# A change to a kernel

A Trainium2 kernel in raw Bass. Each change is traced through the code before it is run; then its result is given, and at the end why.

## The inputs

From the reference program:

~~~python
kernel_name = 'mk_macaron_d1_jaxref_r8_f244ec'
_drawn_inputs = setup_inputs
def setup_inputs(seed: int=0):
    np.random.seed(seed)
    _w = jnp.asarray
    def _L0_attn_setup():
        import jax, jax.numpy as jnp
        import numpy as np
        B, T, D, P, ALPHA, PR = (4, 512, 128, 64, 4, 64)
        key = jax.random.key(seed)
        ks = jax.random.split(key, 9)
        g = lambda k, shape, scale: jax.random.normal(k, shape, jnp.float32) * scale
        return {'x': jax.random.normal(ks[0], (B, T, D), jnp.float32), 'W_toP': g(ks[1], (D, P), D ** (-0.5)), 'W_U': g(ks[2], (D, P, ALPHA), D ** (-0.5)), 'W_F': g(ks[3], (D, P), D ** (-0.5)), 'W_V': g(ks[4], (P, ALPHA), 1.0), 'W_lam': g(ks[5], (P, PR), P ** (-0.5)), 'B_mat': g(ks[6], (P, PR), P ** (-0.5)), 'C_mat': g(ks[7], (PR, P), PR ** (-0.5)), 'W_fromP': g(ks[8], (P, D), P ** (-0.5))}
    _L0_attn_in = _L0_attn_setup()
    def _L0_ffn_setup():
        import jax, jax.numpy as jnp
        import numpy as np
        HIDDEN = 128
        NUM_EXPERTS = 8
        TOP_K = 2
        B, S = (2, 256)
        key = jax.random.key(seed)
        k1, k2, k3, k4, k5 = jax.random.split(key, 5)
        d, dff, E = (HIDDEN, 4 * HIDDEN, NUM_EXPERTS)
        x = jax.random.normal(k1, (B, S, d), dtype=jnp.float32)
        W1 = jax.random.normal(k2, (E, d, dff), dtype=jnp.float32) * (1.0 / np.sqrt(d))
        b1 = jax.random.normal(k3, (E, dff), dtype=jnp.float32) * 0.01
        W2 = jax.random.normal(k4, (E, dff, d), dtype=jnp.float32) * (1.0 / np.sqrt(dff))
        b2 = jax.random.normal(k5, (E, d), dtype=jnp.float32) * 0.01
        return {'x': x, 'W1': W1, 'b1': b1, 'W2': W2, 'b2': b2}
    _L0_ffn_in = _L0_ffn_setup()
    _d = {'L0_attn_x': _L0_attn_in['x'], 'L0_attn_W_toP': _L0_attn_in['W_toP'], 'L0_attn_W_U': _L0_attn_in['W_U'], 'L0_attn_W_F': _L0_attn_in['W_F'], 'L0_attn_W_V': _L0_attn_in['W_V'], 'L0_attn_W_lam': _L0_attn_in['W_lam'], 'L0_attn_B_mat': _L0_attn_in['B_mat'], 'L0_attn_C_mat': _L0_attn_in['C_mat'], 'L0_attn_W_fromP': _L0_attn_in['W_fromP'], 'L0_ffn_W1': _L0_ffn_in['W1'], 'L0_ffn_b1': _L0_ffn_in['b1'], 'L0_ffn_W2': _L0_ffn_in['W2'], 'L0_ffn_b2': _L0_ffn_in['b2']}
    _x0 = _d['L0_attn_x']
    _d['L0_attn_x'] = jax.random.normal(jax.random.fold_in(jax.random.key(seed), 1), (16, 512, 128), dtype=_x0.dtype)
    del _x0
    return _d
def setup_inputs(seed=0):
    import zlib
    import numpy as np
    out = dict(_drawn_inputs(seed))
    spreads = {}
    factors = {'L0_ffn_b1': 8.0, 'L0_ffn_b2': 8.0}
    for name, (base, spread) in spreads.items():
        noise = np.random.default_rng([zlib.crc32(name.encode()), seed]).standard_normal(out[name].shape)
        drawn = base * np.exp(spread * noise) if base else spread * noise
        out[name] = jnp.asarray(drawn.astype(out[name].dtype))
    for name, factor in factors.items():
        out[name] = (out[name] * factor).astype(out[name].dtype)
    return out
~~~

## The kernel

This version passes the check below. Parts that the changes do not touch are left out, as marked.

~~~python
from contextlib import ExitStack
import concourse.bass as bass
from concourse import mybir
F32, F16, I32 = mybir.dt.float32, mybir.dt.float16, mybir.dt.int32
ALU = mybir.AluOpType
ACT = mybir.ActivationFunctionType
AX = mybir.AxisListType
PE_E, ACT_E, DVE_E = mybir.EngineType.PE, mybir.EngineType.Activation, mybir.EngineType.DVE
P = 128
EPS = 1e-5
def macaron_kernel(nc, x, W_toP, W_U, W_F, W_V, W_lam, B_mat, C_mat, W_fromP, W1, b1, W2, b2, out):
    B, T, D = x.shape
    E, _, DFF = W1.shape
    R = W_lam.shape[1]
    NA = W_U.shape[2]
    N = B * T
    NT = N // P
    FT = 256
    SUB = FT // P
    NJ = N // FT + E - 1
    NB = NJ * SUB
    CH = DFF // P
    RW = D + 2
    SLOTS = 4
    AHEAD, BEHIND = 3, 2
    XC = 8
    NX = NT // XC
    NPAIR = B // 2
    BY_DVE = 5
    GRP = 16
    WS = CH * 2 * P
# ... lines 32 to 35 left out
    with ExitStack() as ctx:
        def sb(name, shape, dt=F32):
            return ctx.enter_context(nc.sbuf_tensor(name, shape, dt))
        def sem(name):
            return ctx.enter_context(nc.semaphore(name))
        rows = nc.dram_tensor("rows", [N + 1, RW], F32, kind="Internal").ap()
        x1d = nc.dram_tensor("x1d", [N, D], F32, kind="Internal").ap()
        rows_t = rows[1:N + 1, :].rearrange("(t p) d -> p t d", p=P)
        x1_t = x1d.rearrange("(t p) d -> p t d", p=P)
        ps = ctx.enter_context(nc.psum_tensor("ps", [P, 8, 512], F32))
        H = [ps[:, 2 * e:2 * e + 2, :].rearrange("p a (b n) -> p (a b) n", n=FT) for e in range(2)]
        Y = [ps[:, 4 + k, :].rearrange("p (s n) -> p s n", s=SUB) for k in range(2)]
        XTP = ps[:, 6, 0:FT]
        X = sb("X", [P, NT, RW])
        bn = sb("bn", [P, NT, 6])
# ... lines 51 to 59 left out
        fold1 = sb("fold1", [P, P])
        diag2 = sb("diag2", [P, P])
        minus16 = sb("minus16", [P, P], F16)
        b2r = sb("b2r", [P, E, D])
        b2t = sb("b2t", [P, E, D])
        onehot_b = sb("onehot_b", [P, NT // GRP, P, GRP], F16)
        onehot_a = sb("onehot_a", [P, NT // GRP, NB, GRP], F16)
        iota_rep = sb("iota_rep", [P, P, GRP], F16)
# ... lines 68 to 72 left out
        scl = scl_i[:].bitcast(F32)
        sbit = sb("sbit", [P, 3], I32)
        ident = sb("ident", [P, P])
# ... lines 76 to 104 left out
        tcmp = sb("tcmp", [P, NJ + 1, E])
        tcls = sb("tcls", [P, NJ + 1])
        tcl1 = sb("tcl1", [P, NJ + 1])
        tabf = sb("tabf", [P, 3, NJ + 1])
        tab_w = sb("tab_w", [P, NJ + 1, 2], I32)
        tab_b2 = sb("tab_b2", [P, NJ + 1], I32)
        l_a = sb("l_a", [P, NT])
# ... lines 112 to 117 left out
        G = [sb(f"G{k}", [P, SUB, RW]) for k in range(SLOTS)]
# ... lines 119 to 121 left out
        hhi = [[sb(f"hhi{k}{e}", [P, CH, FT], F16) for e in range(2)] for k in range(2)]
        hlo = [[sb(f"hlo{k}{e}", [P, CH, FT], F16) for e in range(2)] for k in range(2)]
        O = [sb(f"O{k}", [P, SUB, D]) for k in range(SLOTS)]
# ... lines 125 to 141 left out
        XN = [pool2[:, k * XC * D:(k + 1) * XC * D].rearrange("p (t d) -> p t d", d=D) for k in range(2)]
        NXT = 3
        pool3 = onehot_b[:].rearrange("p g n t -> p (g n t)").bitcast(F32)
        XT = [z.rearrange("p (h t) -> p h t", h=2) for z in (
            pool2[:, 2 * XC * D:3 * XC * D], pool2[:, 3 * XC * D:4 * XC * D], pool3[:, 0:XC * D])]
        FG = pool1[:, 0:T]
        UU, LAM, SS = ([pool1[:, (1 + 2 * i + k) * T:(2 + 2 * i + k) * T] for k in range(2)] for i in range(3))
        x_in = [sem(f"x_in{c}") for c in range(NX)]
        x1_in = [sem(f"x1_in{c}") for c in range(NX)]
        w_in = [sem(f"w_in{i}") for i in range(4)]
# ... lines 152 to 161 left out
        scale_ready = sem("scale_ready")
# ... lines 163 to 168 left out
        w_rest = sem("w_rest")
        w_lo = sem("w_lo")
        b2_sum = sem("b2_sum")
        b2_ready = sem("b2_ready")
        att_pool = sem("att_pool")
        att_t = sem("att_t")
        att_ts = sem("att_ts")
        att_m = sem("att_m")
# ... lines 177 to 191 left out
        table_ready = sem("table_ready")
# ... lines 193 to 197 left out
        h_ready = [sem(f"h_ready{e}") for e in range(2)]
        hi_done = [sem(f"hi_done{e}") for e in range(2)]
        lo_done = [sem(f"lo_done{e}") for e in range(2)]
        res_done = sem("res_done")
        y_ready = sem("y_ready")
        y_half = sem("y_half")
        o_ready = sem("o_ready")
        scat = [sem(f"scat{k}") for k in range(SLOTS)]
        mxn0 = sem("mxn0")
# ... lines 207 to 218 left out
        def of_slot(k):
            return (NJ - k + SLOTS - 1) // SLOTS
        class Tile:
            def __init__(self, r, j):
                self.r, self.j = r, j
                self.k, self.slot = j % 2, j % SLOTS
            def __add__(self, n):
                return Tile(self.r, self.j + n)
            def done(self):
                return self.r * NJ + self.j + 1
            def moved(self):
                return 16 * SUB * (self.r * of_slot(self.slot) + self.j // SLOTS + 1)
            def valid(self):
                return 0 <= self.j < NJ
        def table(engine, tab, width, top):
            def load(j):
                _, vals = nc.values_load_multi_w_load_instructions(
                    tab[0:1, j * width:(j + 1) * width], engines=[engine], min_val=0, max_val=top,
                    skip_runtime_bounds_check_because="the table is worked out from classes clamped to 0 .. E - 1")
                return vals
            return load
        tok_pool = (1, 3)
        def fused(v, link, out, tmp, in0, scalar, in1, op0, op1):
            if v is nc.vector:
                return v.scalar_tensor_tensor(out=out, in0=in0, scalar=scalar, in1=in1, op0=op0, op1=op1)
            link(v.tensor_scalar(tmp, in0, scalar, None, op0))
            return v.tensor_tensor(out, tmp, in1, op1)
# ... lines 246 to 264 left out
        def class_sum(v, link, t0, n):
            s = slice(t0, t0 + n)
            link(v.tensor_tensor(l_a[:, s], X[:, s, 0], X[:, s, 1], ALU.add))
            link(v.tensor_tensor(l_b[:, s], l_a[:, s], l_m[:, s], ALU.subtract))
            return v.tensor_tensor(cls_s[:, s], l_b[:, s], l_y[:, s], ALU.mult)
        def chain(eng, step_done):
            count = [0]
            def link(ins, tiles=None):
                count[0] += 1
                ins.then_inc(step_done, 1)
                if tiles:
                    tiles.pop(0)()
                eng.wait_ge(step_done, count[0])
            return link
        @block.sync
        def _(sp):
            for c in range(NX):
                sp.dma_start(X[:, c * XC:(c + 1) * XC, 0:D], x_t[:, c * XC:(c + 1) * XC, :]).then_inc(x_in[c], 16)
            sp.wait_ge(x_in[NX // 2], 16)
            sp.dma_start(w1r[:], W1.rearrange("e d f -> d e f")).then_inc(w_in[0], 16)
            sp.dma_start(w2r[:], W2.rearrange("e (c p) d -> p e c d", p=P)).then_inc(w_in[2], 16)
            sp.dma_start(b2r[:], b2.rearrange("e d -> (e d)")[None, :].to_broadcast([P, E * D]).rearrange(
                "p (e d) -> p e d", e=E)).then_inc(w_in[3], 16)
            sp.wait_ge(const_dve, 1)
            sp.dma_start(rows[0:1, :], zeros[0:1, 0:RW]).then_inc(zero_row, 16)
            sp.wait_ge(stats_ready, 1)
            for g in range(2):
                s = slice(g * NT // 2, (g + 1) * NT // 2)
                sp.dma_start(rows_t[:, s, :], X[:, s, :]).then_inc(rows_out[0], 16)
            sp.wait_ge(b1_lo, 1)
            for half, src in enumerate((b1h, b1l)):
                sp.dma_start(w1s[P - 1:P, :, half * DFF:(half + 1) * DFF], src[:]).then_inc(b1_in, 16)
            sp.wait_ge(rows_out[0], 32)
            for k in range(SLOTS):
                sp.wait_ge(scat[k], 16 * SUB * of_slot(k))
            for c in range(NX):
                sp.dma_start(X[:, c * XC:(c + 1) * XC, 0:D], x1_t[:, c * XC:(c + 1) * XC, :]).then_inc(x1_in[c], 16)
            for g in range(NPAIR // 2):
                sp.wait_ge(ln3_ready[g], 1)
                s = slice(2 * g * XC, 2 * (g + 1) * XC)
                sp.dma_start(rows_t[:, s, :], X[:, s, :]).then_inc(rows_out[1], 16)
            sp.wait_ge(rows_out[1], 16 * NPAIR // 2)
            for k in range(SLOTS):
                sp.wait_ge(scat[k], 2 * 16 * SUB * of_slot(k))
        @block.gpsimd
        def _(pool):
# ... lines 311 to 334 left out
            g.tensor_copy(wB[:, 0:R], wf[:]).then_inc(att_pool, 1)
            def exponent(col, bound):
                link(g.tensor_scalar(sbit[:, col], bound.bitcast(I32), 2.0 ** -23, 60.0, ALU.mult, ALU.max))
                link(g.tensor_scalar(sbit[:, col], sbit[:, col], -0.5, (156.0 + 254.0) / 2 - 0.25, ALU.mult, ALU.add))
            def power(col):
                return g.tensor_scalar(scl_i[:, col], sbit[:, col], 2.0 ** 23, None, ALU.mult)
            c1, c2, c3 = slice(0, 1), slice(1, 2), slice(2, 3)
            pool.wait_ge(sum_in, 1)
            link(g.tensor_scalar(sums[:, c2], sums[:, c2], 4.0, None, ALU.mult))
            link(g.tensor_scalar(sums[:, c1], sums[:, c1], 4.0 * D, None, ALU.mult))
            link(g.tensor_tensor(sums[:, c1], sums[:, c1], sums[:, c2], ALU.add))
            exponent(c1, sums[:, c1])
            power(c1).then_inc(scale_ready, 1)
            pool.wait_ge(b1_hi, 2)
            g.tensor_tensor(b1l[:], b1f[:], b1h[:], ALU.subtract).then_inc(b1_lo, 1)
            pool.wait_ge(sum_in, 2)
            exponent(c2, sums[:, c3])
            power(c2).then_inc(scale_ready, 1)
            link(g.tensor_tensor(sbit[:, c3], sbit[:, c1], sbit[:, c2], ALU.add))
            link(g.tensor_scalar(sbit[:, c3], sbit[:, c3], -1.0, 3.0 * 127.0 - 2.0, ALU.mult, ALU.add))
            power(c3).then_inc(scale_ready, 1)
            pool.wait_ge(w_in[3], 16)
            g.tensor_tensor(b2t[:, 0:E - 1, :], b2r[:, 0:E - 1, :], b2r[:, 1:E, :], ALU.add)
            g.tensor_tensor(b2t[:, E - 1, :], b2r[:, E - 1, :], b2r[:, 0, :], ALU.add).then_inc(b2_sum, 1)
            def middle():
                for g3 in range(NPAIR // 2 - 1):
                    pool.wait_ge(bn3_done, g3 + 1)
                    link(moments(g, link, 2 * g3 * XC, 2 * XC))
                    class_sum(g, link, 2 * g3 * XC, 2 * XC).then_inc(ln3_ready[g3], 1)
            for r in range(2):
                if r == 1:
                    middle()
                for k in range(tok_pool[r]):
                    pool.wait_ge(sel_a, sum(tok_pool[:r]) + k + 1)
                    g.tensor_tensor(onehot_a[:, k], onehot_a[:, k], tokid[:, None, k * GRP:(k + 1) * GRP].to_broadcast(
                        [P, NB, GRP]), ALU.mult).then_inc(tok_by[0], 1)
                dst = x1d if r == 0 else out.rearrange("b t d -> (b t) d")
                def gather(tile, idx):
                    for s in range(SUB):
                        nc.gpsimd.indirect_dma_start(
                            out=G[tile.slot][:, s, :], out_offset=None, in_=rows,
                            in_offset=bass.IndirectOffsetOnAxis(ap=idx[:, s:s + 1], axis=0)).then_inc(gath[tile.slot], 16)
                def scatter(tile, idx):
                    for s in range(SUB):
                        nc.gpsimd.indirect_dma_start(
                            out=dst, out_offset=bass.IndirectOffsetOnAxis(ap=idx[:, SUB + s:SUB + s + 1], axis=0),
                            in_=O[tile.slot][:, s, :], in_offset=None,
                            bounds_check=N - 1, oob_is_err=False).then_inc(scat[tile.slot], 16)
                pool.wait_ge(route_ready, 1 + r)
                pool.wait_ge(rows_out[r], 32 if r == 0 else 16 * (NPAIR // 2))
                pool.wait_ge(zero_row, 16)
                for m in range(AHEAD):
                    gather(Tile(r, m), places[:, m, :])
                pool.wait_ge(back_ready, 1 + r)
                for j in range(NJ + BEHIND):
                    tile, idx = Tile(r, j), places[:, j + AHEAD, :]
                    if j + AHEAD < NJ:
                        if j >= 1:
                            pool.wait_ge(res_done, (tile + -1).done())
                        gather(tile + AHEAD, idx)
                    if j >= BEHIND:
                        pool.wait_ge(o_ready, (tile + -BEHIND).done())
                        scatter(tile + -BEHIND, idx)
        @block.scalar
        def _(act):
            nc.scalar.dma_start(b1r[:], b1).then_inc(w_in[1], 16)
            nc.scalar.dma_start(wtop[:], W_toP).then_inc(a_in, 16)
            nc.scalar.dma_start(wu[:], W_U).then_inc(a_in, 16)
# ... lines 403 to 413 left out
            nc.scalar.activation(iota_rep[:], iota_f[:].rearrange("p (n a) -> p n a", a=1).to_broadcast([P, P, GRP]),
                                 ACT.Copy).then_inc(iota_ready, 1)
            act.wait_ge(att_t, 1)
            nc.scalar.activation(wtT[:], ps[0:R, 5, 0:P], ACT.Copy)
# ... lines 418 to 439 left out
            act.wait_ge(sum_pe, 2)
            nc.scalar.activation(sums[:, 2:3], ps[:, 6, 2:3], ACT.Copy).then_inc(sum_in, 1)
            def half_of(i, lo):
                e = i % E
                if i < E:
                    return w1s[0:P - 1, e, lo * DFF:(lo + 1) * DFF], ps[0:P - 1, 2 + i % 4, :]
                return w2s[:, e, :, lo * P:(lo + 1) * P], ps[:, 2 + i % 4, :].rearrange("p (c d) -> p c d", d=D)
            def w_high(i):
                act.wait_ge(w_full, i + 1)
                dst, src = half_of(i, 0)
                nc.scalar.activation(dst, src, ACT.Copy).then_inc(w_hi, 1)
            def w_low(i):
                act.wait_ge(w_rest, i + 1)
                dst, src = half_of(i, 1)
                nc.scalar.activation(dst, src, ACT.Copy).then_inc(w_lo, 1)
            w_high(0)
            for i in range(1, 2 * E):
                if i == E - 1:
                    act.wait_ge(scale_ready, 2)
                    nc.scalar.activation(diag2[:], ident[:], ACT.Identity, scale=scl[:, 1:2]).then_inc(diag_ready, 1)
                w_high(i)
                w_low(i - 1)
            w_low(2 * E - 1)
            act.wait_ge(b2_sum, 1)
            nc.scalar.activation(b2t[:], b2t[:], ACT.Copy, scale=0.25).then_inc(b2_ready, 1)
            def ffn(r):
                def high(tile, e):
                    act.wait_ge(h_ready[e], tile.done())
                    if tile.j >= 2:
                        act.wait_ge(y_ready, (tile + -2).done())
                    nc.scalar.activation(hhi[tile.k][e][:], H[e], ACT.Relu).then_inc(hi_done[e], 1)
                def x_high(tile):
                    act.wait_ge(xt_ready, tile.done())
                    if tile.j >= 2:
                        act.wait_ge(h_ready[1], (tile + -2).done())
                    nc.scalar.activation(xhi[tile.k][:], XTP, ACT.Copy).then_inc(xhi_ready, 1)
                def normalise(tile):
                    act.wait_ge(gath[tile.slot], tile.moved())
                    if tile.j >= 1:
                        act.wait_ge(xt_ready, (tile + -1).done())
                    for s in range(SUB):
                        g = G[tile.slot]
                        ins = nc.scalar.activation(xn[:, s, 0:D - 1], g[:, s, 0:D - 1], ACT.Identity,
                                                   bias=g[:, s, D:D + 1], scale=g[:, s, D + 1:D + 2])
                    ins.then_inc(xn_ready, 1)
                normalise(Tile(r, 0))
                x_high(Tile(r, 0))
                normalise(Tile(r, 1))
                for j in range(NJ):
                    tile = Tile(r, j)
                    high(tile, 0)
                    if j + 1 < NJ:
                        x_high(tile + 1)
                    if j + 2 < NJ:
                        normalise(tile + 2)
                    high(tile, 1)
            ffn(0)
            def evac(q):
                act.wait_ge(mxt, q + 1)
                if q >= NXT:
                    act.wait_ge(mout, 2 * (q - NXT + 1))
                nc.scalar.activation(XT[q % NXT][:], ps[:, 0:2, :], ACT.Copy).then_inc(mev, 1)
            def norm(q, h):
                act.wait_ge(ln2_ready[q // 2], 1)
                if q >= 2:
                    act.wait_ge(mxt, q - 1)
                for u in range(h * XC // 2 if q else BY_DVE, (h + 1) * XC // 2):
                    t = q * XC + u
                    ins = nc.scalar.activation(XN[q % 2][:, u, :], X[:, t, 0:D], ACT.Identity,
                                               bias=X[:, t, D:D + 1], scale=X[:, t, D + 1:D + 2])
                ins.then_inc(mxn, 1)
# ... lines 511 to 534 left out
        def _(pe):
# ... lines 536 to 544 left out
            def warm(n, bank=0):
                for _ in range(n):
                    nc.tensor.matmul(ps[:, bank, :], ones16[:], ones_row[:], start=True, stop=True)
            sort_warm = (30, 6, 6, 0)
            def w_times(i):
                e = i % E
                if i == 0:
                    pe.wait_ge(att_w, 1)
                    pe.wait_ge(diag_ready, 1)
                if i == E:
                    pe.wait_ge(diag_ready, 2)
                if i >= 4:
                    pe.wait_ge(w_lo, i - 3)
                src = w1r[:, e, :] if i < E else w2r[:, e].rearrange("p c d -> p (c d)")
                nc.tensor.matmul(ps[:, 2 + i % 4, :], (fold1 if i < E else diag2)[:], src, start=True, stop=False,
                                 skip_group_check=True).then_inc(w_full, 1)
            def w_less(i):
                e = i % E
                pe.wait_ge(w_hi, i + 1)
                k, src = (P - 1, w1s[0:P - 1, e, 0:DFF]) if i < E else (P, w2s[:, e, :, 0:P])
                nc.tensor.matmul(ps[:, 2 + i % 4, :], minus16[0:k, :], src, start=False, stop=True,
                                 skip_group_check=True).then_inc(w_rest, 1)
            def sort(r):
                pe.wait_ge(oh_ready, r + 1)
                o = oh[:].rearrange("p e t -> p (e t)")
                nc.tensor.matmul(ps[:, 0, :], upper16[:], o, start=True, stop=True)
                nc.tensor.matmul(ps[:, 1, :], ones16[:], o, start=True, stop=True).then_inc(rank_ready, 1)
                if r == 0:
                    pe.wait_ge(sq_done, 1)
                    nc.tensor.matmul(ps[:, 6, 0:2], ones[:], sq[:, 0:2], start=True, stop=True).then_inc(sum_pe, 1)
                    w_times(0)
                    w_times(1)
                    pe.wait_ge(sq_done, 2)
                    nc.tensor.matmul(ps[:, 6, 2:3], ones[:], sq[:, 2:3], start=True, stop=True,
                                     skip_group_check=True).then_inc(sum_pe, 1)
                    w_times(2)
                    w_less(0)
                    w_times(3)
                    w_less(1)
                    w_less(2)
                for t in range(NT):
                    g, u = t // GRP, t % GRP
                    if u == 0 and r == 0:
                        for i in range(4 + 2 * g, 6 + 2 * g):
                            w_times(i)
                            w_less(i - 1)
                    if u == 0 and r == 1:
                        warm(sort_warm[g], 4)
                    if u == 0:
                        pe.wait_ge(sel_b, r * (NT // GRP) + g + 1)
                        if g < tok_pool[r]:
                            pe.wait_ge(tok_by[0], sum(tok_pool[:r]) + g + 1)
                        else:
                            pe.wait_ge(tok_by[1], r * (NT // GRP) + g + 1 - sum(tok_pool[:r + 1]))
                    ins = nc.tensor.matmul(ps[:, 7, g * NB:(g + 1) * NB], onehot_b[:, g, :, u], onehot_a[:, g, :, u],
                                           start=(t == 0), stop=(t == NT - 1), skip_group_check=True)
                ins.then_inc(perm_ready, 1)
            def ffn(r):
                load, held = table(PE_E, tab_w[:].rearrange("p j e -> p (j e)"), 2, (E - 1) * WS), {}
                w1v = w1s[:].rearrange("p e f -> p (e f)")
                w2v = w2s[:].rearrange("p e c f -> p (e c f)")
                def layer1(tile, e):
                    pe.wait_ge(xlo_ready, tile.done())
                    if tile.j >= 1:
                        pe.wait_ge(lo_done[e], (tile + -1).done())
                    for c in range(CH):
                        hi = w1v[:, bass.ds(held[tile.j][e] + c * P, P)]
                        lo = w1v[:, bass.ds(held[tile.j][e] + DFF + c * P, P)]
                        o = H[e][:, c, :]
                        nc.tensor.matmul(o, hi, xhi[tile.k][:], start=True, stop=False)
                        nc.tensor.matmul(o, hi, xlo[tile.k][:], start=False, stop=False)
                        ins = nc.tensor.matmul(o, lo, xhi[tile.k][:], start=False, stop=True)
                    ins.then_inc(h_ready[e], 1)
                def layer2(tile, e):
                    pe.wait_ge(lo_done[e], tile.done())
                    if e == 0 and tile.j >= 2:
                        pe.wait_ge(o_ready, (tile + -2).done())
                    for c in range(CH):
                        w = w2v[:, bass.ds(held[tile.j][e] + c * 2 * P, 2 * P)]
                        wh = w2v[:, bass.ds(held[tile.j][e] + c * 2 * P, P)]
                        for s in range(SUB):
                            tok = slice(s * P, (s + 1) * P)
                            first = e == 0 and c == 0 and s == 0
                            nc.tensor.matmul(Y[tile.k][:, s, :], hhi[tile.k][e][:, c, tok], w,
                                             start=first, stop=False, skip_group_check=True)
                            ins = nc.tensor.matmul(Y[tile.k][:, s, 0:P], hlo[tile.k][e][:, c, tok], wh, start=False,
                                                   stop=(e == 1 and c == CH - 1), skip_group_check=True)
                    if e == 1:
                        ins.then_inc(y_ready, 1)
                def step(tile):
                    now, nxt, was = tile.valid(), (tile + 1).valid(), tile.j >= 1
                    early = tile.j == NJ - 1
                    if now:
                        layer1(tile, 0)
                    if nxt:
                        pe.wait_ge(xn_ready, (tile + 1).done())
                        if tile.j >= 0:
                            pe.wait_ge(xlo_ready, tile.done())
                        for s in range(SUB):
                            ins = nc.tensor.transpose(XTP[:, s * P:(s + 1) * P], xn[:, s, :], ident[:])
                        ins.then_inc(xt_ready, 1)
                    if tile.j == -1:
                        warm(5)
                    if early:
                        layer1(tile, 1)
                    if was:
                        layer2(tile + -1, 0)
                    if now and not early:
                        layer1(tile, 1)
                    if was:
                        layer2(tile + -1, 1)
                pe.wait_ge(table_ready, 1 + r)
                for j in range(-1, NJ + 1):
                    if 0 <= j < NJ:
                        held[j] = load(j)
                    step(Tile(r, j))
                    held.pop(j - 1, None)
            sort(0)
            for i in range(12, 2 * E):
                w_times(i)
                w_less(i - 1)
            w_less(2 * E - 1)
            pe.wait_ge(w_lo, 2 * E)
            pe.wait_ge(b1_in, 32)
            warm(8)
            ffn(0)
            def xpose(q):
                if q == 0:
                    pe.wait_ge(mxn0, 1)
                pe.wait_ge(mxn, 2 * q + 1)
                if q >= 1:
                    pe.wait_ge(mev, q)
                for u in range(XC):
                    ins = nc.tensor.transpose(ps[:, u // 4, (u % 4) * P:(u % 4 + 1) * P], XN[q % 2][:, u, :], ident[:])
                ins.then_inc(mxt, 1)
            def outp(q, h):
                pe.wait_ge(mscan, q + 1)
                if q >= 1:
                    pe.wait_ge(mx2, 2 * q - 1 + h)
                for u in range(4):
                    o = ps[:, 5 + h, u * P:(u + 1) * P]
                    nc.tensor.matmul(o, XT[q % NXT][:, h, u * P:(u + 1) * P], m1[:], start=True, stop=False)
                    ins = nc.tensor.matmul(o, SS[q % 2][:, u * P:(u + 1) * P], m2[h][:], start=False, stop=True)
                ins.then_inc(mout, 1)
# ... lines 689 to 716 left out
        def _(dve):
            v = nc.vector
            link = chain(dve, dve_step)
            def row_stats(c):
                for t in range(c * XC, (c + 1) * XC):
                    ins = v.bn_stats(bn[:, t, :], X[:, t, 0:D])
                return ins
# ... lines 724 to 754 left out
            def sort(r):
# ... lines 756 to 787 left out
                for g in range(NT // GRP):
# ... lines 789 to 797 left out
                    v.tensor_tensor(onehot_b[:, g], iota_rep[:], b_h[:, None, s].to_broadcast([P, P, GRP]),
                                    ALU.is_equal).then_inc(sel_b, 1)
                dve.wait_ge(perm_ready, r + 1)
                gp = ps[:, 7, 0:NT // GRP * NB].rearrange("p (g n) -> p g n", n=NB)
                link(v.scalar_tensor_tensor(out=gm[:], in0=gp, scalar=0.0, in1=goff[:].rearrange(
                    "p (g a) -> p g a", a=1).to_broadcast([P, NT // GRP, NB]), op0=ALU.is_gt, op1=ALU.mult))
                link(v.tensor_tensor(gm[:], gm[:], gp, ALU.add))
                link(v.tensor_reduce(g_f[:], gm[:].rearrange("p g n -> p n g"), AX.X, ALU.add))
                v.tensor_copy(places[:, 0:NJ, 0:SUB], g_f[:].rearrange("p (j s) -> p j s", s=SUB)).then_inc(route_ready, 1)
                link(v.tensor_scalar(s_f[:], g_f[:], 0.0, float(2 * N + 1), ALU.is_equal, ALU.mult))
                v.scalar_tensor_tensor(out=places[:, AHEAD + BEHIND:, SUB:2 * SUB], in0=g_f[:].rearrange("p (j s) -> p j s", s=SUB),
# ... lines 809 to 813 left out
                link(v.tensor_scalar(tcls[:], tcls[:], float(E - 1), None, ALU.min))
                link(v.tensor_scalar(tcl1[:], tcls[:], float(E - 1), -float(E), ALU.is_ge, ALU.mult))
                link(v.scalar_tensor_tensor(out=tcl1[:], in0=tcls[:], scalar=1.0, in1=tcl1[:], op0=ALU.add, op1=ALU.add))
                for col, (src, by) in enumerate(((tcls, WS), (tcl1, WS), (tcls, D))):
                    ins = v.tensor_scalar(tabf[:, col, :], src[:], float(by), None, ALU.mult)
                link(ins)
                v.tensor_copy(tab_w[:], tabf[:, 0:2, :].rearrange("p c j -> p j c"))
                v.tensor_copy(tab_b2[:], tabf[:, 2, :]).then_inc(table_ready, 1)
            sort(0)
            dve.wait_ge(b2_ready, 1)
            dve.wait_ge(scale_ready, 3)
            def ffn(r):
                load = table(DVE_E, tab_b2[:], 1, (E - 1) * D)
                b2v = b2t[:].rearrange("p e d -> p (e d)")
                def x_low(tile):
                    dve.wait_ge(xhi_ready, tile.done())
                    v.tensor_tensor(xlo[tile.k][:], XTP, xhi[tile.k][:], ALU.subtract).then_inc(xlo_ready, 1)
                def low(tile, e):
                    dve.wait_ge(hi_done[e], tile.done())
                    v.scalar_tensor_tensor(out=hlo[tile.k][e][:], in0=H[e], scalar=0.0, in1=hhi[tile.k][e][:], op0=ALU.max,
                                           op1=ALU.subtract).then_inc(lo_done[e], 1)
                def residual(tile):
                    b2e = b2v[:, bass.ds(load(tile.j)[0], D)]
                    dve.wait_ge(gath[tile.slot], tile.moved())
                    if tile.j >= SLOTS:
                        dve.wait_ge(scat[tile.slot], (tile + -SLOTS).moved())
                    for s in range(SUB):
                        ins = v.tensor_tensor(O[tile.slot][:, s, :], G[tile.slot][:, s, 0:D], b2e, ALU.add)
                    ins.then_inc(res_done, 1)
                def collect(tile):
                    o = O[tile.slot][:]
                    dve.wait_ge(y_ready, tile.done())
                    v.scalar_tensor_tensor(out=o, in0=Y[tile.k][:, :, 0:P], scalar=scl[:, 2:3], in1=o, op0=ALU.mult,
                                           op1=ALU.add).then_inc(y_half, 1)
                    dve.wait_ge(y_half, tile.done())
                    v.scalar_tensor_tensor(out=o, in0=Y[tile.k][:, :, P:2 * P], scalar=scl[:, 2:3], in1=o,
                                           op0=ALU.mult, op1=ALU.add).then_inc(o_ready, 1)
                x_low(Tile(r, 0))
                for j in range(NJ):
                    tile = Tile(r, j)
                    low(tile, 0)
                    if j + 1 < NJ:
                        x_low(tile + 1)
                    residual(tile)
                    low(tile, 1)
                    if j >= 1:
                        collect(tile + -1)
                collect(Tile(r, NJ - 1))
            ffn(0)
            def stats2(g):
                def tile(t):
                    if t % XC == 0:
                        dve.wait_ge(x1_in[t // XC], 16)
                    ins = v.bn_stats(bn[:, t, :], X[:, t, 0:D])
                    if t == 2 * (g + 1) * XC - 1:
                        ins.then_inc(bn2_done, 1)
                return [lambda t=t: tile(t) for t in range(2 * g * XC, 2 * (g + 1) * XC)]
            def stats3(q, h):
                def tile(t):
                    ins = v.bn_stats(bn[:, t, :], X[:, t, 0:D])
                    if t % (2 * XC) == 2 * XC - 1:
                        ins.then_inc(bn3_done, 1)
                return [lambda t=t: tile(t) for t in range(q * XC + 4 * h, q * XC + 4 * h + 4)]
            def run(tiles):
                while tiles:
                    tiles.pop(0)()
            def finish2(g, tiles):
                def filled(ins):
                    link(ins, tiles)
                dve.wait_ge(bn2_done, g + 1)
                moments(v, filled, 2 * g * XC, 2 * XC).then_inc(ln2_ready[g], 1)
            def add_out(q, tiles=None):
                for h in range(2):
                    dve.wait_ge(mout, 2 * q + h + 1)
                    s = slice(q * XC + 4 * h, q * XC + 4 * h + 4)
                    v.tensor_tensor(X[:, s, 0:D], X[:, s, 0:D], ps[:, 5 + h, :].rearrange("p (t d) -> p t d", d=D),
                                    ALU.add).then_inc(mx2, 1)
                    if tiles is None:
                        dve.wait_ge(mx2, 2 * q + h + 1)
                        run(stats3(q, h))
                    else:
                        tiles += stats3(q, h)
                dve.wait_ge(mx2, 2 * q + 2)
# ... lines 897 to 934 left out
_INS = ['L0_attn_x', 'L0_attn_W_toP', 'L0_attn_W_U', 'L0_attn_W_F', 'L0_attn_W_V', 'L0_attn_W_lam',
        'L0_attn_B_mat', 'L0_attn_C_mat', 'L0_attn_W_fromP', 'L0_ffn_W1', 'L0_ffn_b1', 'L0_ffn_W2', 'L0_ffn_b2']
def kernel(**inputs):
# ... lines 938 to 943 left out
    for name in _INS:
        a = _np.ascontiguousarray(inputs[name])
        arrays[f"in_{name}"] = a
        args.append(nc.dram_tensor(f"in_{name}", a.shape, _mybir.dt.from_np(a.dtype), kind="ExternalInput").ap())
    shape = inputs['L0_attn_x'].shape
    args.append(nc.dram_tensor("out_0", shape, _mybir.dt.float32, kind="ExternalOutput").ap())
# ... lines 950 to 953 left out
~~~

## The check

Each version is built for the chip and then run in the instruction-level simulator with its race detector on. The run must end, and the outputs must be finite and agree with the reference within bounds. A version can fail by a data race, a semaphore race, a deadlock, NaN or inf, wrong values, a read of memory that it has not written, or a refusal by the build. The simulator fills memory that was never written with NaN and refuses most reads of bytes that still belong to an earlier tile.

## Change 1, to the kernel above

~~~diff
--- before.py
+++ after.py
@@ -21,7 +21,7 @@
     NB = NJ * SUB
     CH = DFF // P
     RW = D + 2
-    SLOTS = 4
+    SLOTS = 6
     AHEAD, BEHIND = 3, 2
     XC = 8
     NX = NT // XC
@@ -44,7 +44,8 @@
         x1_t = x1d.rearrange("(t p) d -> p t d", p=P)
         ps = ctx.enter_context(nc.psum_tensor("ps", [P, 8, 512], F32))
         H = [ps[:, 2 * e:2 * e + 2, :].rearrange("p a (b n) -> p (a b) n", n=FT) for e in range(2)]
-        Y = [ps[:, 4 + k, :].rearrange("p (s n) -> p s n", s=SUB) for k in range(2)]
+        YT = [ps[:, 4 + k, 0:FT] for k in range(2)]
+        YB = ps[:, 7, 0:FT].rearrange("p (s n) -> p s n", s=SUB)
         XTP = ps[:, 6, 0:FT]
         X = sb("X", [P, NT, RW])
         bn = sb("bn", [P, NT, 6])
@@ -60,8 +61,10 @@
         fold1 = sb("fold1", [P, P])
         diag2 = sb("diag2", [P, P])
         minus16 = sb("minus16", [P, P], F16)
-        b2r = sb("b2r", [P, E, D])
-        b2t = sb("b2t", [P, E, D])
+        b2r = sb("b2r", [E, 2, D])
+        b2s = sb("b2s", [E, D])
+        b2t = sb("b2t", [P, E])
+        yt = [sb(f"yt{k}", [P, FT]) for k in range(2)]
         onehot_b = sb("onehot_b", [P, NT // GRP, P, GRP], F16)
         onehot_a = sb("onehot_a", [P, NT // GRP, NB, GRP], F16)
         iota_rep = sb("iota_rep", [P, P, GRP], F16)
@@ -105,7 +108,7 @@
         tcmp = sb("tcmp", [P, NJ + 1, E])
         tcls = sb("tcls", [P, NJ + 1])
         tcl1 = sb("tcl1", [P, NJ + 1])
-        tabf = sb("tabf", [P, 3, NJ + 1])
+        tabf = sb("tabf", [P, 2, NJ + 1])
         tab_w = sb("tab_w", [P, NJ + 1, 2], I32)
         tab_b2 = sb("tab_b2", [P, NJ + 1], I32)
         l_a = sb("l_a", [P, NT])
@@ -169,7 +172,10 @@
         w_rest = sem("w_rest")
         w_lo = sem("w_lo")
         b2_sum = sem("b2_sum")
+        b2_t = sem("b2_t")
         b2_ready = sem("b2_ready")
+        yt_ready = sem("yt_ready")
+        yb_ready = sem("yb_ready")
         att_pool = sem("att_pool")
         att_t = sem("att_t")
         att_ts = sem("att_ts")
@@ -198,9 +204,7 @@
         h_ready = [sem(f"h_ready{e}") for e in range(2)]
         hi_done = [sem(f"hi_done{e}") for e in range(2)]
         lo_done = [sem(f"lo_done{e}") for e in range(2)]
-        res_done = sem("res_done")
         y_ready = sem("y_ready")
-        y_half = sem("y_half")
         o_ready = sem("o_ready")
         scat = [sem(f"scat{k}") for k in range(SLOTS)]
         mxn0 = sem("mxn0")
@@ -283,8 +287,9 @@
             sp.wait_ge(x_in[NX // 2], 16)
             sp.dma_start(w1r[:], W1.rearrange("e d f -> d e f")).then_inc(w_in[0], 16)
             sp.dma_start(w2r[:], W2.rearrange("e (c p) d -> p e c d", p=P)).then_inc(w_in[2], 16)
-            sp.dma_start(b2r[:], b2.rearrange("e d -> (e d)")[None, :].to_broadcast([P, E * D]).rearrange(
-                "p (e d) -> p e d", e=E)).then_inc(w_in[3], 16)
+            sp.dma_start(b2r[:, 0, :], b2).then_inc(w_in[3], 16)
+            sp.dma_start(b2r[0:E - 1, 1, :], b2[1:E, :]).then_inc(w_in[3], 16)
+            sp.dma_start(b2r[E - 1:E, 1, :], b2[0:1, :]).then_inc(w_in[3], 16)
             sp.wait_ge(const_dve, 1)
             sp.dma_start(rows[0:1, :], zeros[0:1, 0:RW]).then_inc(zero_row, 16)
             sp.wait_ge(stats_ready, 1)
@@ -353,9 +358,8 @@
             link(g.tensor_tensor(sbit[:, c3], sbit[:, c1], sbit[:, c2], ALU.add))
             link(g.tensor_scalar(sbit[:, c3], sbit[:, c3], -1.0, 3.0 * 127.0 - 2.0, ALU.mult, ALU.add))
             power(c3).then_inc(scale_ready, 1)
-            pool.wait_ge(w_in[3], 16)
-            g.tensor_tensor(b2t[:, 0:E - 1, :], b2r[:, 0:E - 1, :], b2r[:, 1:E, :], ALU.add)
-            g.tensor_tensor(b2t[:, E - 1, :], b2r[:, E - 1, :], b2r[:, 0, :], ALU.add).then_inc(b2_sum, 1)
+            pool.wait_ge(w_in[3], 48)
+            g.tensor_tensor(b2s[:], b2r[:, 0, :], b2r[:, 1, :], ALU.add).then_inc(b2_sum, 1)
             def middle():
                 for g3 in range(NPAIR // 2 - 1):
                     pool.wait_ge(bn3_done, g3 + 1)
@@ -389,8 +393,8 @@
                 for j in range(NJ + BEHIND):
                     tile, idx = Tile(r, j), places[:, j + AHEAD, :]
                     if j + AHEAD < NJ:
-                        if j >= 1:
-                            pool.wait_ge(res_done, (tile + -1).done())
+                        if j + AHEAD >= SLOTS:
+                            pool.wait_ge(o_ready, (tile + (AHEAD - SLOTS)).done())
                         gather(tile + AHEAD, idx)
                     if j >= BEHIND:
                         pool.wait_ge(o_ready, (tile + -BEHIND).done())
@@ -460,9 +464,17 @@
                 w_high(i)
                 w_low(i - 1)
             w_low(2 * E - 1)
-            act.wait_ge(b2_sum, 1)
-            nc.scalar.activation(b2t[:], b2t[:], ACT.Copy, scale=0.25).then_inc(b2_ready, 1)
+            act.wait_ge(b2_t, 1)
+            nc.scalar.activation(b2t[:], ps[:, 6, FT:FT + E], ACT.Copy, scale=0.25).then_inc(b2_ready, 1)
             def ffn(r):
+                load = table(ACT_E, tab_b2[:], 1, E - 1)
+                def turn(tile):
+                    bias = b2t[:, bass.ds(load(tile.j)[0], 1)]
+                    act.wait_ge(y_ready, tile.done())
+                    if tile.j >= 2:
+                        act.wait_ge(yb_ready, (tile + -2).done())
+                    nc.scalar.activation(yt[tile.k][:], YT[tile.k], ACT.Identity, bias=bias,
+                                         scale=scl[:, 2:3]).then_inc(yt_ready, 1)
                 def high(tile, e):
                     act.wait_ge(h_ready[e], tile.done())
                     if tile.j >= 2:
@@ -482,6 +494,9 @@
                         ins = nc.scalar.activation(xn[:, s, 0:D - 1], g[:, s, 0:D - 1], ACT.Identity,
                                                    bias=g[:, s, D:D + 1], scale=g[:, s, D + 1:D + 2])
                     ins.then_inc(xn_ready, 1)
+                act.wait_ge(table_ready, 1 + r)
+                act.wait_ge(scale_ready, 3)
+                act.wait_ge(b2_ready, 1)
                 normalise(Tile(r, 0))
                 x_high(Tile(r, 0))
                 normalise(Tile(r, 1))
@@ -493,6 +508,9 @@
                     if j + 2 < NJ:
                         normalise(tile + 2)
                     high(tile, 1)
+                    if j >= 1:
+                        turn(tile + -1)
+                turn(Tile(r, NJ - 1))
             ffn(0)
             def evac(q):
                 act.wait_ge(mxt, q + 1)
@@ -618,21 +636,25 @@
                 def layer2(tile, e):
                     pe.wait_ge(lo_done[e], tile.done())
                     if e == 0 and tile.j >= 2:
-                        pe.wait_ge(o_ready, (tile + -2).done())
+                        pe.wait_ge(yt_ready, (tile + -2).done())
                     for c in range(CH):
-                        w = w2v[:, bass.ds(held[tile.j][e] + c * 2 * P, 2 * P)]
-                        wh = w2v[:, bass.ds(held[tile.j][e] + c * 2 * P, P)]
-                        for s in range(SUB):
-                            tok = slice(s * P, (s + 1) * P)
-                            first = e == 0 and c == 0 and s == 0
-                            nc.tensor.matmul(Y[tile.k][:, s, :], hhi[tile.k][e][:, c, tok], w,
-                                             start=first, stop=False, skip_group_check=True)
-                            ins = nc.tensor.matmul(Y[tile.k][:, s, 0:P], hlo[tile.k][e][:, c, tok], wh, start=False,
-                                                   stop=(e == 1 and c == CH - 1), skip_group_check=True)
+                        hi = w2v[:, bass.ds(held[tile.j][e] + c * 2 * P, P)]
+                        lo = w2v[:, bass.ds(held[tile.j][e] + c * 2 * P + P, P)]
+                        first, last = e == 0 and c == 0, e == 1 and c == CH - 1
+                        nc.tensor.matmul(YT[tile.k], hi, hhi[tile.k][e][:, c, :], start=first, stop=False)
+                        nc.tensor.matmul(YT[tile.k], hi, hlo[tile.k][e][:, c, :], start=False, stop=False)
+                        ins = nc.tensor.matmul(YT[tile.k], lo, hhi[tile.k][e][:, c, :], start=False, stop=last)
                     if e == 1:
                         ins.then_inc(y_ready, 1)
+                def turn_back(tile):
+                    pe.wait_ge(yt_ready, tile.done())
+                    if tile.j >= 1:
+                        pe.wait_ge(o_ready, (tile + -1).done())
+                    for s in range(SUB):
+                        ins = nc.tensor.transpose(YB[:, s, :], yt[tile.k][:, s * P:(s + 1) * P], ident[:])
+                    ins.then_inc(yb_ready, 1)
                 def step(tile):
-                    now, nxt, was = tile.valid(), (tile + 1).valid(), tile.j >= 1
+                    now, nxt, was = tile.valid(), (tile + 1).valid(), 1 <= tile.j <= NJ
                     early = tile.j == NJ - 1
                     if now:
                         layer1(tile, 0)
@@ -645,6 +667,8 @@
                         ins.then_inc(xt_ready, 1)
                     if tile.j == -1:
                         warm(5)
+                    if tile.j >= 2:
+                        turn_back(tile + -2)
                     if early:
                         layer1(tile, 1)
                     if was:
@@ -654,7 +678,7 @@
                     if was:
                         layer2(tile + -1, 1)
                 pe.wait_ge(table_ready, 1 + r)
-                for j in range(-1, NJ + 1):
+                for j in range(-1, NJ + 2):
                     if 0 <= j < NJ:
                         held[j] = load(j)
                     step(Tile(r, j))
@@ -664,6 +688,8 @@
                 w_times(i)
                 w_less(i - 1)
             w_less(2 * E - 1)
+            pe.wait_ge(b2_sum, 1)
+            nc.tensor.transpose(ps[:, 6, FT:FT + E], b2s[:], ident[0:E, 0:E]).then_inc(b2_t, 1)
             pe.wait_ge(w_lo, 2 * E)
             pe.wait_ge(b1_in, 32)
             warm(8)
@@ -814,17 +840,13 @@
                 link(v.tensor_scalar(tcls[:], tcls[:], float(E - 1), None, ALU.min))
                 link(v.tensor_scalar(tcl1[:], tcls[:], float(E - 1), -float(E), ALU.is_ge, ALU.mult))
                 link(v.scalar_tensor_tensor(out=tcl1[:], in0=tcls[:], scalar=1.0, in1=tcl1[:], op0=ALU.add, op1=ALU.add))
-                for col, (src, by) in enumerate(((tcls, WS), (tcl1, WS), (tcls, D))):
-                    ins = v.tensor_scalar(tabf[:, col, :], src[:], float(by), None, ALU.mult)
+                for col, src in enumerate((tcls, tcl1)):
+                    ins = v.tensor_scalar(tabf[:, col, :], src[:], float(WS), None, ALU.mult)
                 link(ins)
                 v.tensor_copy(tab_w[:], tabf[:, 0:2, :].rearrange("p c j -> p j c"))
-                v.tensor_copy(tab_b2[:], tabf[:, 2, :]).then_inc(table_ready, 1)
+                v.tensor_copy(tab_b2[:], tcls[:]).then_inc(table_ready, 1)
             sort(0)
-            dve.wait_ge(b2_ready, 1)
-            dve.wait_ge(scale_ready, 3)
             def ffn(r):
-                load = table(DVE_E, tab_b2[:], 1, (E - 1) * D)
-                b2v = b2t[:].rearrange("p e d -> p (e d)")
                 def x_low(tile):
                     dve.wait_ge(xhi_ready, tile.done())
                     v.tensor_tensor(xlo[tile.k][:], XTP, xhi[tile.k][:], ALU.subtract).then_inc(xlo_ready, 1)
@@ -832,32 +854,22 @@
                     dve.wait_ge(hi_done[e], tile.done())
                     v.scalar_tensor_tensor(out=hlo[tile.k][e][:], in0=H[e], scalar=0.0, in1=hhi[tile.k][e][:], op0=ALU.max,
                                            op1=ALU.subtract).then_inc(lo_done[e], 1)
-                def residual(tile):
-                    b2e = b2v[:, bass.ds(load(tile.j)[0], D)]
+                def collect(tile):
+                    dve.wait_ge(yb_ready, tile.done())
                     dve.wait_ge(gath[tile.slot], tile.moved())
                     if tile.j >= SLOTS:
                         dve.wait_ge(scat[tile.slot], (tile + -SLOTS).moved())
-                    for s in range(SUB):
-                        ins = v.tensor_tensor(O[tile.slot][:, s, :], G[tile.slot][:, s, 0:D], b2e, ALU.add)
-                    ins.then_inc(res_done, 1)
-                def collect(tile):
-                    o = O[tile.slot][:]
-                    dve.wait_ge(y_ready, tile.done())
-                    v.scalar_tensor_tensor(out=o, in0=Y[tile.k][:, :, 0:P], scalar=scl[:, 2:3], in1=o, op0=ALU.mult,
-                                           op1=ALU.add).then_inc(y_half, 1)
-                    dve.wait_ge(y_half, tile.done())
-                    v.scalar_tensor_tensor(out=o, in0=Y[tile.k][:, :, P:2 * P], scalar=scl[:, 2:3], in1=o,
-                                           op0=ALU.mult, op1=ALU.add).then_inc(o_ready, 1)
+                    v.tensor_tensor(O[tile.slot][:], YB, G[tile.slot][:, :, 0:D], ALU.add).then_inc(o_ready, 1)
                 x_low(Tile(r, 0))
                 for j in range(NJ):
                     tile = Tile(r, j)
                     low(tile, 0)
                     if j + 1 < NJ:
                         x_low(tile + 1)
-                    residual(tile)
+                    if j >= 2:
+                        collect(tile + -2)
                     low(tile, 1)
-                    if j >= 1:
-                        collect(tile + -1)
+                collect(Tile(r, NJ - 2))
                 collect(Tile(r, NJ - 1))
             ffn(0)
             def stats2(g):
~~~

### Trace

1. Hunks in order.
- SLOTS 4 to 6: G, O, scat, gath, of_slot, moved.
- Y becomes YT (banks 4, 5, columns 0:256) and YB (bank 7, columns 0:256).
- b2r [8,2,128], b2s [8,128], b2t [128,8], yt two of [128,256] fp32.
- tabf loses a column.
- New semaphores b2_t, yt_ready, yb_ready; res_done and y_half go.
- Three DMAs into b2r on w_in[3].
- Pool waits for 48 and adds into b2s.
- The gather guard moves from res_done to o_ready.
- ACT copies ps[:, 6, 256:264] into b2t; new turn with a register-indexed bias; three new waits; turn calls.
- PE layer2 swaps operands; new turn_back; was is bounded; loop runs to NJ+1; b2 transpose into bank 6.
- DVE: tab_b2 holds tcls; residual and two waits go; collect is one add.

2. Numbers. N = 8192, FT = 256, NJ = 32 + 7 = 39, NB = 78, CH = 4, WS = 1024. of_slot with 6 slots: 7, 7, 7, 6, 6, 6, sum 39. The final SP waits on scat use of_slot and follow.

3. Space. Old b2r and b2t took 4096 + 4096 bytes per partition. New b2r 1024, b2s 512, b2t 32, yt 2048: 3616. Two more G (2 x 1040) and two more O (2 x 1024): 4128. New 7744 against old 8192, so SBUF shrinks. Semaphores: three added, two removed, four more for slots. Growth is small.

4. The b2 path. w_in[3] takes 3 x 16; Pool waits for 48, the full total, so all three have landed. b2s row e is b2[e] + b2[(e+1) mod 8], as before. The transpose has in [8,128], identity [8,8], out [128,8] fp32 in PSUM. Does the write to bank 6 meet another engine? The earlier reader is ACT's copy of `ps[:, 6, 2:3]`, printed before `w_high(0)`. PE's `w_less(15)` waits w_hi 16, which ACT raises many instructions later on its strict FIFO queue. The later reader is ACT's b2t copy behind `b2_t`. The next PE write to bank 6 is the XTP transpose in step(-1), behind `xn_ready` 1. ACT raises that in normalise(0), after the b2t copy and `act.wait_ge(b2_ready, 1)`, and PE's wait on `xn_ready` closes the bank conflict. In round 1 the `b2_ready` wait is already met.

5. Deadlock at setup? PE waits b2_sum, which Pool raises after the exponent chain. That chain needs sum_in 2, from ACT before w_high(0), and nothing from PE after sort(0). ACT waits b2_t after w_low(15); PE issues the transpose before `pe.wait_ge(w_lo, 2 * E)`. No cycle forms.

6. Removed DVE waits. `b2_ready` and `scale_ready` 3 guarded b2t and scl[:, 2:3]. Both reads moved to ACT, which now carries both waits, plus `table_ready` 1 + r for tab_b2. Is tab_b2 overwritten in sort(1) while ACT still loads round 0 entries? DVE's collect(38) waits yb_ready 39, which needs yt_ready 39 from turn(38), issued after its load. The load has to finish first, since the activation uses its value.

7. YT. layer2(t, 0) at c = 0 starts the bank with start=True; the other 23 matmuls accumulate on the same 256 columns, 128 partitions. One group per bank. Stationary hi and lo are [128 dff, 128 d], moving hhi[:, c, :] is [128 dff, 256], so YT[d, tok] holds the three products that the old code formed. Reuse at t+2 waits `yt_ready` (t).done(). turn(t) reads behind `y_ready` t.done(). yt[k] is rewritten behind `yb_ready` (t-2).done(). turn computes scale x YT + 0.25 x pair sum per partition d, matching the old residual plus collect. Banks 4 and 5 were last read at setup by w_low, behind `w_lo` 16.

8. YB in bank 7. sort writes and DVE reads bank 7; the DVE reads are linked before table_ready, which PE awaits before its loop. turn_back(t) waits `o_ready` (t-1).done(), the collect that read YB. For t = 0 in round 1, collect(38) of round 0 precedes table_ready 2 on DVE. Two fp32 transposes fill disjoint columns with no accumulation. PE's sort(1) starts bank 7 after `oh_ready` 2, raised in DVE's sort(1); those lines are left out. sort(1) begins with start=True at t = 0 and clears the bits.

9. G and O slots. G is now read until collect. Gather of tile j+3 at j >= 3 waits o_ready (j-3).done(), the previous owner of that slot: j = 3 gathers tile 6 into slot 0 after o_ready 1. normalise(0) also read G[0]; collect(0) follows it through xn_ready, h_ready, y_ready, yt_ready, yb_ready. For j = 35, tile 38, slot 2, waits o_ready 33 (tile 32). O is rewritten behind scat (t-6).moved(). In round 1, tile 0 moved = 32 x (7 + 1) = 256, the exact total; the next gather on that slot waits for the collect, so no later DMA fills the count.

10. Steady-state cycle? PE step j: layer1(j,0), transposes(j+1), turn_back(j-2), layer2(j-1,0), layer1(j,1), layer2(j-1,1).
- turn_back(j-2) needs turn(j-2), at the end of ACT trip j-1, which needs y_ready from the end of step j-1. Available.
- It needs collect(j-3), in DVE trip j-1, which needs turn_back(j-3) from step j-1. Available.
- transposes(j+1) need normalise(j+1) in ACT trip j-1, hence gather(j+1) in Pool trip j-2, after scatter(j-5) and o_ready (j-5). collect(j-5) is in DVE trip j-3. Earlier.
- DVE trip j: x_low(j+1) needs x_high(j+1), after high(j,0) and transposes(j+1). collect(j-2) needs turn_back(j-2), which precedes layer2(j-1,0). low(j,1) needs layer1(j,1), which waits only low(j-1,1).
- ACT normalise(j+2) needs gather(j+2) in Pool trip j-1, after scatter(j-4) and collect(j-4) in DVE trip j-2. Earlier.
Tail: step 39 runs turn_back(37) and layer2(38); step 40 has was false and runs turn_back(38), behind collect(37) and turn(38). held[38] is popped after step 39. Counts of yt_ready, yb_ready and o_ready are 39 per round. No cycle.

11. Operand legality. collect reads one PSUM tensor and one SBUF tensor. layer2's stationary slices are register-offset as in layer1, 128 wide, top 7168 + 896 + 128 = 8192, inside w2v. The new form is `bias = b2t[:, bass.ds(load(tile.j)[0], 1)]`: a [128,1] fp32 SBUF pointer at a register-held offset, range 0..7 inside 8 columns. The Trainium skill, ScalarE: Activation LUTs, allows [128,1] pointer operands for bias and scale; on a register-held offset for them the Trainium skill does not say. ACT loads one value per turn, 78 in all. This step stays open on the builder.

12. Weighing. Every new PSUM, SBUF and slot access found a closing wait, the arithmetic matches, and no cycle appeared. The riskiest new access is the b2t copy from bank 6 against the XTP transpose, closed by PE's wait on `xn_ready` 1, which ACT raises in normalise(0) after the copy. The remaining possible fault is a build refusal of the register-indexed bias, which the printed lines neither show nor exclude. The forecast is a pass, with a refusal second.

Verdict before the run: it passes the check (chance of passing: 62 in 100).

### Result

The version passed the check. It also gave the right result on a Trainium2 chip.

## Why change 1 passed

A near version failed with a data race:

~~~text
PsumBankConflict: PSUM bank conflict (core 0): PE WRITE(ps) and the earlier DVE READ(ps) both use PSUM bank 4, partitions 0-31, and nothing orders them: the earlier instruction is DVE instruction #169 and engine PE is only synchronized with DVE instructions through #168.
Prior Instruction I-19354 : DVE TensorTensor wait:S[gath0]>=32 out=[dt.float32@O0_set:[[256, 128], [1, 256]]] in=[dt.float32@ps_set+2304:[[4096, 128], [1, 256]], dt.float32@G0_set:[[260, 128], [130, 2], [1, 128]]] op=AluOpType.add  update:S[o_ready]++1
[cut]
~~~

From that version to this one:

~~~diff
--- before.py
+++ after.py
@@ -46,5 +46,5 @@
         H = [ps[:, 2 * e:2 * e + 2, :].rearrange("p a (b n) -> p (a b) n", n=FT) for e in range(2)]
         YT = [ps[:, 4 + k, 0:FT] for k in range(2)]
-        YB = [ps[:, 4 + k, FT:2 * FT].rearrange("p (s n) -> p s n", s=SUB) for k in range(2)]
+        YB = ps[:, 7, 0:FT].rearrange("p (s n) -> p s n", s=SUB)
         XTP = ps[:, 6, 0:FT]
         X = sb("X", [P, NT, RW])
@@ -649,8 +649,8 @@
                 def turn_back(tile):
                     pe.wait_ge(yt_ready, tile.done())
-                    if tile.j >= 2:
-                        pe.wait_ge(o_ready, (tile + -2).done())
+                    if tile.j >= 1:
+                        pe.wait_ge(o_ready, (tile + -1).done())
                     for s in range(SUB):
-                        ins = nc.tensor.transpose(YB[tile.k][:, s, :], yt[tile.k][:, s * P:(s + 1) * P], ident[:])
+                        ins = nc.tensor.transpose(YB[:, s, :], yt[tile.k][:, s * P:(s + 1) * P], ident[:])
                     ins.then_inc(yb_ready, 1)
                 def step(tile):
@@ -860,5 +860,5 @@
                     if tile.j >= SLOTS:
                         dve.wait_ge(scat[tile.slot], (tile + -SLOTS).moved())
-                    v.tensor_tensor(O[tile.slot][:], YB[tile.k], G[tile.slot][:, :, 0:D], ALU.add).then_inc(o_ready, 1)
+                    v.tensor_tensor(O[tile.slot][:], YB, G[tile.slot][:, :, 0:D], ALU.add).then_inc(o_ready, 1)
                 x_low(Tile(r, 0))
                 for j in range(NJ):
~~~

The tightest place is the new PSUM buffer YB, which PE writes in `turn_back` and DVE reads in `collect`. The rule is in the message and in the Trainium skill, PSUM — Partial Sum Buffer: two engines must be ordered per bank and quadrant, even on disjoint columns.

The near version put YB in `ps[:, 4 + k, FT:2 * FT]`, in the bank of YT. The message's read starts at 2304 = 4 x 512 + 256 with `gath0>=32`: collect of tile 0. The PE write is not named. It is likely the first matmul of layer2 for tile 2 with e = 0, into YT[0]. It waits `lo_done[0]` 3 from low(2, 0) and `yt_ready` 1, and DVE issues collect(0) after low(2, 0) and x_low(3). The `o_ready` wait for collect(0) stood in `turn_back` of tile 2, which PE issues after this matmul, so it did not guard it. In the earlier kernel, layer2 itself waited `o_ready` of tile -2.

Here `YB = ps[:, 7, 0:FT]` leaves banks 4 and 5 to PE and ACT inside the loop, ordered by `y_ready` and `yt_ready`. Inside the loop only `turn_back` writes bank 7, behind `pe.wait_ge(o_ready, (tile + -1).done())`; `collect` reads behind `yb_ready`. By the skill page the near version would raise a collision error on a chip when the two overlap (not run).

The trace in hindsight. Steps 7 and 8 decided it: one accumulation group per YT bank with PE and ACT ordered both ways, and the `o_ready` wait that closes bank 7.

Step 10 says the gather in Pool trip j-2 comes "after scatter(j-5) and o_ready (j-5). collect(j-5) is in DVE trip j-3". The trip before scatters tile j-5, and that part recounts. One clause of step 10 is false as written: it says layer1(j,1) "waits only low(j-1,1)", but `layer1` also carries `pe.wait_ge(xlo_ready, tile.done())`. That wait is already met at layer1(j,0), so the finding of no cycle stands.

The result settles step 11's open doubt: the register-indexed bias builds and gave the right result on the chip. Step 8 rested on left-out lines for `oh_ready` in sort(1), and step 9's slot counts on the left-out declaration of `gath`.

To carry over. When a new PSUM buffer is placed in spare columns, list every engine that touches that bank under any name, and check that each PE write there waits for the last DVE or ACT read of the bank, not only of the same columns.
